# A change to a kernel

A Trainium2 kernel in Tile. Each change is traced through the code before it is run; then its result is given, and at the end why.

## The inputs

The reference program's inputs, by name, type and shape:

~~~text
x: float32 [64, 32, 256]
ctx_1024: float32 [64, 257, 128]
mask_BxS2_bf1: bool [64, 257]
L0_xattn_Wq: float32 [256, 2048]
L0_xattn_Wk: float32 [128, 1024]
L0_xattn_Wv: float32 [128, 1024]
L0_xattn_Wo: float32 [2048, 256]
L0_attn_Wqkv_w: float32 [768, 256]
L0_attn_Wqkv_b: float32 [768]
L0_attn_out_w: float32 [256, 256]
L0_attn_out_b: float32 [256]
L0_ffn_router_w: float32 [64, 256]
L0_ffn_w_gate: float32 [64, 256, 96]
L0_ffn_w_up: float32 [64, 256, 96]
L0_ffn_w_down: float32 [64, 96, 256]
L1_xattn_Wq: float32 [256, 2048]
L1_xattn_Wk: float32 [128, 2048]
L1_xattn_Wv: float32 [128, 2048]
L1_xattn_Wo: float32 [2048, 256]
L1_xattn_gq: float32 [128]
L1_xattn_gk: float32 [128]
L1_attn_wq_codes: float32 [256, 2048]
L1_attn_wq_scales: float32 [8, 2048]
L1_attn_bq: float32 [2048]
L1_attn_wk_codes: float32 [256, 2048]
L1_attn_wk_scales: float32 [8, 2048]
L1_attn_bk: float32 [2048]
L1_attn_wv_codes: float32 [256, 2048]
L1_attn_wv_scales: float32 [8, 2048]
L1_attn_bv: float32 [2048]
L1_attn_wo_codes: float32 [2048, 256]
L1_attn_wo_scales: float32 [64, 256]
L1_attn_bo: float32 [256]
L1_ffn_gate_w: float32 [256, 8]
L1_ffn_fc1_w: float32 [8, 256, 256]
L1_ffn_fc1_b: float32 [8, 256]
L1_ffn_fc2_w: float32 [8, 256, 256]
L1_ffn_fc2_b: float32 [8, 256]
L1_ffn_alpha: float32 [8]
~~~

## The kernel

This version passes the check below. Parts that the changes do not touch are left out, as marked.

~~~python
from contextlib import ExitStack
import concourse.bass as bass
import concourse.tile as tile
from concourse import mybir
from concourse.masks import make_identity
from concourse._compat import with_exitstack
F32 = mybir.dt.float32
FR = mybir.dt.float32r
I32 = mybir.dt.int32
U8 = mybir.dt.uint8
AF = mybir.ActivationFunctionType
ALU = mybir.AluOpType
AX = mybir.AxisListType
PSUM = bass.MemoryType.PSUM
DRAM = bass.MemoryType.DRAM
T, D, B, S = 2048, 256, 64, 32
KV, KVP, CD = 257, 258, 128
H, HD = 16, 128
NT = T // 128
GT = 2
NG = NT // GT
GN = GT * 128
BIG = 1e30
SCALE = float(1.0 / (HD ** 0.5))
EPS = 1e-5
QTB = 6
PB = 2
VOB = 1
HP = 3500
MORE = 2
BADE = "a"
WQ = lambda nc: nc.sync
DQ = lambda nc, k: nc.gpsimd if k == "vo" else nc.sync
GB = 10
GS = 4
XTB = 4
LN1 = 1
QNB = 2
PIPE = 5
UXB = 3
EHE = "a"
ELE = "v"
CCB = 4
NBE = lambda nc: nc.vector
BANKS0 = {"a": 3, "b": 2, "c": 3}
BANKS1 = {"c": 2, "q": 2, "a": 2, "b": 2}
PN = "c"
ATB = 2
VOL = 2
KNB = 2
QTAG = "q"
PTAG = "q"
YTAG = "c"
XTAG = "c"
BANKSB = {"c": 2, "a": 1, "b": 1, "r": 1, "k": 3}
NORM = {"a": "avav", "d": "avav"}
KN_MODE = lambda n, q: "AAAAB"[(n * 4 + q) % 5]
REB = 3
BANKSE = {"a": 2, "b": 2, "c": 3, "f": 1}
BANKSF = {"f": 2, "g": 2, "y": 4}
NF = 3
NR = 2
FPS = 2
GA = 6
C1 = (512, 256)
FILL0 = 5
FILLN = 12
RT = "f"
PFH = 2
PFT = 3
RTN = (1, 1, 1, 1)
E, F, CAP = 64, 96, 64
XW = D + 1 + E
TP = T + CAP
STAGES = ("L0_xattn", "L0_attn", "L0_ffn", "L1_xattn", "L1_attn", "L1_ffn")
class K:
    def __init__(self, ctx, tc, io, out):
        self.ctx, self.tc, self.nc, self.io = ctx, tc, tc.nc, io
        nc = self.nc
        self.const = self.pool(ctx, "const", 1)
        self.dram = ctx.enter_context(tc.tile_pool(name="dram", bufs=1, space=DRAM))
        self.ln = self.pool(ctx, "ln", 2)
        self.ident = self.const.tile([128, 128], F32, name="ident")
        make_identity(nc, self.ident)
        self.mhalf = self.const.tile([128, 32], F32, name="mhalf")
# ... lines 86 to 88 left out
        self.over = self.const.tile([1, 1], I32, name="over")
        self.xs = [io["x"]]
        for i, st in enumerate(STAGES):
# ... lines 92 to 94 left out
            self.xs.append(out if i == len(STAGES) - 1 else self.dram.tile([T, D], F32, name=f"x{i}"))
    def slots(self):
        nc = self.nc
        self.x3 = [self.dram.tile([2 * TP, D], F32, name=f"x3{k}") for k in range(2)]
        self.xbuf = self.dram.tile([1 + E * CAP, XW], F32, name="xbuf")
        self.xbuf1 = [self.dram.tile([1 + 8 * C1[h], D + 1], F32, name=f"xbuf1{h}") for h in range(2)]
        self.ybuf1 = [self.dram.tile([n * GN * 2, D], F32, name=f"ybuf1{h}") for h, n in enumerate((GA, NG - GA))]
    def empty(self, pool):
        nc = self.nc
        z = pool.tile([128, 1 + XW], F32, name="empty", bufs=1)
# ... lines 105 to 116 left out
        def fill(n, after=None):
            if after is not None and todo:
                nc.gpsimd.tensor_scalar(z[:, 1:2], after.bitcast(I32), 0.0, 0.0, ALU.mult, ALU.add)
            for _ in range(min(n, len(todo))):
                d, c = todo.pop(0)
                r, w = d.shape
                nc.sync.dma_start(d, z[:r, c : c + w])
        return fill
    def pool(self, es, name, bufs, side="left"):
        return es.enter_context(self.tc.tile_pool(name=name, bufs=bufs, side=side, reuse_waits="tile"))
    def banks(self, es, name, **tags):
        self.ps = {t: es.enter_context(self.tc.tile_pool(name=f"ps{name}{t}", bufs=n, space=PSUM, reuse_waits="tile")) for t, n in tags.items()}
    def stage(self, nm):
        i = STAGES.index(nm)
        self.src, self.dst = self.xs[i], self.xs[i + 1]
    def load_x(self, g, nm):
        xt = self.ln.tile([128, GT, D], F32, name=f"xt_{nm}{g}", tag="xt", bufs=XTB)
        self.nc.sync.dma_start(xt, self.src[g * GN : (g + 1) * GN, :].rearrange("(t p) d -> p t d", p=128))
        return xt
    def store_x(self, t, x):
        self.nc.sync.dma_start(self.dst[t * 128 : (t + 1) * 128, :], x)
    def psum(self, name, tag):
        return self.ps[tag].tile([128, 512], F32, name=name, tag=tag)
    def mm3(self, out, lh, ll, rh, rl, start, stop):
        ps = [(lh, rh)] + ([(lh, rl)] if rl is not None else []) + ([(ll, rh)] if ll is not None else [])
        for k, (a, b) in enumerate(ps):
            self.nc.tensor.matmul(out, a, b, start=start and k == 0, stop=stop and k == len(ps) - 1)
    def mm3r(self, out, ks):
        n = len(ks)
        for k, (lh, ll, rh, rl) in enumerate(ks):
            self.nc.tensor.matmul(out, lh, rh, start=k == 0, stop=False)
            self.nc.tensor.matmul(out, ll, rh, start=False, stop=False)
        for k, (lh, ll, rh, rl) in enumerate(ks):
            self.nc.tensor.matmul(out, lh, rl, start=False, stop=k == n - 1)
    def gcopy(self, out, src):
        self.nc.gpsimd.tensor_scalar(out, src, 1.0, 0.0, ALU.mult, ALU.add)
    def split(self, hi, lo, src, he="a", le="v"):
        nc = self.nc
        if he == "a":
            nc.scalar.copy(hi, src)
        elif he == "v":
            nc.vector.tensor_copy(hi, src)
        else:
            self.gcopy(hi, src)
        e = nc.vector if le == "v" else nc.gpsimd
        e.tensor_tensor(lo, src, hi.bitcast(F32), ALU.subtract)
    def layernorm(self, xt, nm, xn):
        nc = self.nc
        st = self.ln.tile([128, GT, 6], F32, name=f"st_{nm}", tag="st")
        mv = self.ln.tile([128, GT, 2], F32, name=f"mv_{nm}", tag="mv")
        ve = self.ln.tile([128, GT], F32, name=f"ve_{nm}", tag="ve")
        rs = self.ln.tile([128, GT], F32, name=f"rs_{nm}", tag="rs")
# ... lines 169 to 175 left out
    def transposed(self, nm, xn, tag="c"):
        pt = self.psum(f"pT_{nm}", tag)
        p4 = pt.rearrange("p (c i t) -> p c i t", c=2, i=GT)
        for i in range(GT):
            for c in range(2):
                self.nc.tensor.transpose(p4[:, c, i, :], xn[:, i, c * 128 : (c + 1) * 128], self.ident)
        return pt.rearrange("p (c t) -> p c t", c=2)
    def layernorm_T(self, xt, nm, pool, bufs=1):
        return self.split_T(self.layernorm_of(xt, nm, pool, bufs), nm, pool, bufs)
    def layernorm_of(self, xt, nm, pool, bufs=1):
        xn = pool.tile([128, GT, D], F32, name=f"xn_{nm}", tag="xn", bufs=bufs)
        self.layernorm(xt, nm, xn)
        return xn
    def split_T(self, xn, nm, pool, bufs=1):
        xh = pool.tile([128, 2, GN], FR, name=f"xh_{nm}", tag="xh", bufs=bufs)
        xl = pool.tile([128, 2, GN], FR, name=f"xl_{nm}", tag="xl", bufs=bufs)
        self.split(xh, xl, self.transposed(nm, xn))
        return xh, xl
    def fold0(self, wp, fp):
        nc, io = self.nc, self.io
        wqk_h = wp.tile([128, 2, H, CD], FR, name="wqk_h")
        wqk_l = wp.tile([128, 2, H, CD], FR, name="wqk_l")
        for h4 in range(4):
            wq = fp.tile([128, 4, D], F32, name=f"f0wq{h4}", tag="f0wq")
            wk = fp.tile([128, 2, CD], F32, name=f"f0wk{h4}", tag="f0wk")
# ... lines 201 to 209 left out
    def fold_vo(self, nm, wp, fp, wv_of, wo, tag):
        nc, io = self.nc, self.io
        wvo = tuple(wp.tile([128, H, D], FR, name=f"wvo{nm}_{k}") for k in "hl")
        for h2 in range(8):
            sl = slice(h2 * 2, h2 * 2 + 2)
            o = fp.tile([128, 2, D], F32, name=f"fo{nm}{h2}", tag="fo")
# ... lines 216 to 222 left out
    def mask_bias(self, pool):
        nc = self.nc
        m8 = pool.tile([B, KV], U8, name="m8", bufs=1)
        mb = pool.tile([B, KV], F32, name="mb", bufs=1)
        self.mbias = self.dram.tile([B, KV], F32, name="mbias")
        nc.sync.dma_start(m8, self.io["mask"])
        nc.vector.tensor_scalar(mb, m8, BIG, -BIG, ALU.mult, ALU.add)
        nc.sync.dma_start(self.mbias, mb)
    def vo_last(self, nm, vos, pool, wvo_h, wvo_l, tag):
        nc, io = self.nc, self.io
        raw = pool.tile([128, 512], F32, name=f"cl{nm}", tag="sc")[:, :B]
        chl = pool.tile([128, 512], FR, name=f"clh{nm}", tag="sc")
        ch, cl = chl[:, :B], chl[:, B : 2 * B]
        nc.sync.dma_start(raw, io["ctxL"])
        self.split(ch, cl, raw, he="g", le="g")
        for h2 in range(8):
            vh = pool.tile([128, 512], FR, name=f"vlh{nm}{h2}", tag="hi")
            vl = pool.tile([128, 512], F32, name=f"vll{nm}{h2}", tag="co")
# ... lines 241 to 249 left out
    def xattn_setup(self):
        nc = self.nc
        self.pl = [self.const.tile([128, 48], F32, name=f"pl{i}") for i in range(2)]
        self.m_b = self.const.tile([48, 4], F32, name="m_b")
        nc.sync.dma_start(self.m_b, self.io["m_b"])
    def q_tiles(self, nm, g, f):
        return [tuple(self.xp.tile([128, 4, 8, 32], FR, name=f"q{k}{nm}{g}{i}{f}", tag="qt" + k, bufs=QTB) for k in "hl")
                for i in range(GT)]
    def q_store(self, qt, h2, pt):
        src = pt.rearrange("p (h i b q) -> p i h b q", h=2, i=GT, b=4)
        for i in range(GT):
            hi, lo = (a[:, :, (h2 % 4) * 2 : (h2 % 4) * 2 + 2, :].rearrange("p b h q -> p h b q") for a in qt[h2 // 4][i])
            self.split(hi, lo, src[:, i])
# ... lines 263 to 276 left out
    def xattn_tile(self, nm, t, i, cur, nxt, wvo_h, wvo_l, vos, vol):
        xt, step, softmax = cur
        x, qt = xt[:, i, :], step.qt
        nc, io, pool, late = self.nc, self.io, self.xp, self.xlate
        vo = late.tile([48, 4, D], FR, name=f"vo{nm}{t}", tag="vo", bufs=VOB)
# ... lines 282 to 284 left out
        p3 = pl.rearrange("p (b c r) -> p b c r", b=4, c=4)
        ath = [late.tile([128, H // 2, 128], FR, name=f"ath{nm}{t}{f}", tag="ath", bufs=ATB) for f in range(2)]
        atl = [late.tile([128, H // 2, 128], FR, name=f"atl{nm}{t}{f}", tag="atl", bufs=ATB) for f in range(2)]
        pls = late.tile([128, 4, 4], F32, name=f"pls{nm}{t}", tag="pls", bufs=2)
        plh = late.tile([128, 4, 4], FR, name=f"plh{nm}{t}", tag="plh", bufs=2)
        for j in range(4):
            b = t * 4 + j
            cc = pool.tile([128, 2 * KVP + 4 * CD], FR, name=f"cc{nm}{b}", tag="cc", bufs=CCB)
            cTh, cTl = (cc[:, k * KVP : (k + 1) * KVP] for k in range(2))
            cNh, cNl = (cc[:, 2 * KVP + k * 2 * CD : 2 * KVP + (k + 1) * 2 * CD].rearrange("p (k c) -> p k c", k=2) for k in range(2))
            if nm == "a" or not self.ccd:
                cT = pool.tile([128, KVP], F32, name=f"cT{nm}{b}", tag="cT", bufs=2)
                cN = pool.tile([128, 2, CD], F32, name=f"cN{nm}{b}", tag="cN", bufs=2)
# ... lines 298 to 305 left out
            P = late.tile([128, 4, KVP], F32, name=f"P{nm}{b}", tag="P", bufs=PB)
            mx = pool.tile([128, 4], F32, name=f"mx{nm}{b}", tag="mx", bufs=3)
            sm = pool.tile([128, 4], F32, name=f"sm{nm}{b}", tag="sm", bufs=3)
            rc = pool.tile([128, 4], F32, name=f"rc{nm}{b}", tag="rc", bufs=3)
# ... lines 310 to 326 left out
            for k in range(2):
                pth = late.tile([128, 512], FR, name=f"pth{nm}{b}{k}", tag="pth", bufs=2)
                ptl = late.tile([128, 512], FR, name=f"ptl{nm}{b}{k}", tag="ptl", bufs=2)
# ... lines 330 to 353 left out
        pm = late.tile([48, 4, 4, 32], FR, name=f"pm{nm}{t}", tag="pm", bufs=1)
# ... lines 355 to 363 left out
    def L0_xattn(self):
        nc, tc = self.nc, self.tc
        self.stage("L0_xattn")
        self.ccd = [self.dram.tile([128, 2 * KVP + 4 * CD], F32, name=f"ccd{b}") for b in range(B)]
        with ExitStack() as es:
# ... lines 369 to 371 left out
            with ExitStack() as e2:
                fp = self.pool(e2, "f0", 2, "right")
                wqk_h, wqk_l = self.fold0(wq, fp)
                def wv_of(h2):
                    v = fp.tile([128, 1, CD], F32, name=f"f0wv{h2}", tag="f0wv")
                    nc.sync.dma_start(v, self.io["L0_WvT"][:, h2 : h2 + 1, :])
                    return v
# ... lines 379 to 382 left out
            def softmax(b):
                mb = self.xp.tile([128, KV], F32, name=f"mb0{b}", tag="mb", bufs=2)
                nc.sync.dma_start(mb, self.mbias[b : b + 1, :].broadcast_to([128, KV]))
                def f(ch, ps, P, mx, sm):
                    nc.vector.tensor_tensor_reduce(P, ps[:, :KV], mb, -SCALE, BIG / 128, ALU.add, ALU.min, accum_out=mx)
                    nc.scalar.activation(P, P, AF.Exp, bias=mx, scale=-1.0, accum_out=sm)
                return f
# ... lines 390 to 392 left out
                def step(h2):
                    if h2 % 4 == 0:
                        step.qt.append(self.q_tiles("a", g, h2 // 4))
                    pt = self.psum(f"q0{g}{h2}", "c")
                    for i in range(2):
                        for c in range(2):
                            self.mm3(pt[:, i * GN : (i + 1) * GN], wqk_h[:, c, h2 * 2 + i, :], wqk_l[:, c, h2 * 2 + i, :],
                                     xh[:, c, :], xl[:, c, :], c == 0, c == 1)
                    self.q_store(step.qt, h2, pt)
# ... lines 402 to 405 left out
            vos = self.dram.tile([B, 4, 3, 4 * D], F32, name="vosa")
# ... lines 407 to 409 left out
    def load_split(self, pool, tmp, nm, src, shape, he="g", le="g", parts=1, bufs=None, tag="ld_raw"):
        hi = pool.tile(shape, FR, name=nm + "_hi", tag=nm + "_hi", bufs=bufs)
        lo = pool.tile(shape, FR, name=nm + "_lo", tag=nm + "_lo", bufs=bufs)
        step = shape[1] // parts
        for p in range(parts):
            raw = tmp.tile([shape[0], step] + shape[2:], F32, name=f"{nm}_raw{p}", tag=tag)
            sl = slice(p * step, (p + 1) * step)
            self.nc.sync.dma_start(raw, src[:, sl, :])
            self.split(hi[:, sl, :], lo[:, sl, :], raw, he=he, le=le)
        return hi, lo
    def L0_attn(self, es):
        nc, tc, io = self.nc, self.tc, self.io
        AD = 16
        asc = float(1.0 / AD ** 0.5)
        if True:
            wp = self.pool(es, "aw", 1, "right")
            with ExitStack() as e2:
                tmp = self.pool(e2, "awt", 2, "right")
                wh, wl = self.load_split(wp, tmp, "L0a_W", io["L0a_W"], [128, 2, 3 * D], parts=2)
                oh, ol = self.load_split(wp, tmp, "L0a_O", io["L0a_O"], [128, 2, D])
            ap = self.pool(es, "ap", 2, "right")
            bqk = wp.tile([128, 4], F32, name="bqk")
            bv = wp.tile([128, D], F32, name="bv0")
            bo = wp.tile([128, D], F32, name="bo0")
            mk = wp.tile([128, 8], F32, name="mk8")
            mv = wp.tile([128, 4], F32, name="mk4")
            nc.sync.dma_start(bqk, io["L0a_bqk"])
            nc.sync.dma_start(bv, io["L0a_bv"].broadcast_to([128, D]))
            nc.sync.dma_start(bo, io["L0a_bo"].broadcast_to([128, D]))
            nc.sync.dma_start(mk, io["m_8"])
            nc.sync.dma_start(mv, io["m_4"])
            def group(g):
# ... lines 442 to 444 left out
                qk = ap.tile([128, 4, GN], F32, name=f"qk{g}", tag="qk")
                for f2 in range(2):
                    pt = self.psum(f"pqk{g}{f2}", "c")
                    for j in range(2):
                        f = f2 * 2 + j
                        for c in range(2):
                            self.mm3(pt[:, j * GN : (j + 1) * GN], wh[:, c, f * 128 : (f + 1) * 128],
                                     wl[:, c, f * 128 : (f + 1) * 128], xh[:, c, :], xl[:, c, :], c == 0, c == 1)
                        nc.scalar.activation(qk[:, f, :], pt[:, j * GN : (j + 1) * GN], AF.Identity, bias=bqk[:, f : f + 1])
                for i in range(GT):
                    t = g * GT + i
                    ts = slice(i * 128, (i + 1) * 128)
                    pv = self.psum(f"pv{t}", "c")
                    for c in range(2):
                        self.mm3(pv[:, :D], xh[:, c, ts], xl[:, c, ts], wh[:, c, 2 * D :], wl[:, c, 2 * D :], c == 0, c == 1)
                    v = ap.tile([128, D], F32, name=f"v{t}", tag="v")
                    nc.vector.tensor_tensor(v, pv[:, :D], bv, ALU.add)
                    vd = self.dram.tile([4, 32, D], F32, name=f"vd{t}", tag="vd", bufs=4)
                    nc.sync.dma_start(vd.rearrange("b k d -> (b k) d"), v)
                    vr = ap.tile([128, 4, D], F32, name=f"vr{t}", tag="vr")
                    for r in range(4):
                        nc.sync.dma_start(vr[r * 32 : (r + 1) * 32], vd.rearrange("b k d -> k b d"))
                    vb = ap.tile([128, 4, 4, 4, AD], F32, name=f"vb{t}", tag="vb")
                    nc.gpsimd.tensor_tensor(
                        vb.rearrange("p b c h d -> p (b c) h d"),
                        vr.rearrange("p b (c h d) -> p (b c) h d", c=4, h=4),
                        mv.unsqueeze(1).unsqueeze(3).broadcast_to([128, 16, 4, AD]), ALU.mult)
                    qb = ap.tile([128, 2, 4, 8, 32], F32, name=f"qb{t}", tag="qb")
                    for c in range(2):
                        e = nc.gpsimd if c == 0 else nc.vector
                        e.tensor_tensor(
                            qb[:, c], qk[:, c, ts].rearrange("p (b q) -> p b q", b=4).unsqueeze(2).broadcast_to([128, 4, 8, 32]),
                            mk.unsqueeze(1).unsqueeze(3).broadcast_to([128, 4, 8, 32]), ALU.mult)
                    ps = self.psum(f"as{t}", "a")
                    p3 = ps.rearrange("p (n k) -> p n k", k=32)
                    for b in range(4):
                        for ch in range(4):
                            c, hf = ch // 2, ch % 2
                            nc.tensor.matmul(
                                p3[:, b * 4 + ch, :], qb[:, c, b, hf * 4 : hf * 4 + 4, :].rearrange("p h q -> p (h q)"),
                                qk[:, 2 + c, i * 128 + b * 32 : i * 128 + b * 32 + 32], start=True, stop=True)
                    mx = ap.tile([128, 16], F32, name=f"amx{t}", tag="amx")
                    sm = ap.tile([128, 16], F32, name=f"asm{t}", tag="asm")
                    rc = ap.tile([128, 16], F32, name=f"arc{t}", tag="arc")
                    P = ap.tile([128, 16, 32], F32, name=f"aP{t}", tag="aP")
                    PT = ap.tile([128, 16, 32], F32, name=f"aPT{t}", tag="aPT")
                    nc.vector.tensor_reduce(mx, p3, AX.X, ALU.max)
                    nc.vector.tensor_tensor(P, p3, mx.unsqueeze(2).broadcast_to([128, 16, 32]), ALU.subtract)
                    nc.scalar.activation(P, P, AF.Exp, scale=asc)
# ... lines 494 to 505 left out
                    ah = ap.tile([128, 2, 128], FR, name=f"ah{t}", tag="ah")
                    al = ap.tile([128, 2, 128], FR, name=f"al{t}", tag="al")
# ... lines 508 to 516 left out
    def L0_router(self, es, keep):
        nc, tc, io = self.nc, self.tc, self.io
        BF = mybir.dt.bfloat16
        if True:
# ... lines 521 to 523 left out
            self.off = keep.tile([128, 1], F32, name="off")
            rtok = rp.tile([128, NT], F32, name="rtok0")
            nc.sync.dma_start(self.off, io["off"])
            nc.sync.dma_start(rtok, io["rtok0"])
            rw = rp.tile([128, 2, E], F32, name="rw")
            nc.sync.dma_start(rw, io["router_T"])
            ecol = rp.tile([128, E], F32, name="ecol")
            nc.sync.dma_start(ecol, io["ecol"].broadcast_to([128, E]))
            ut32 = rp.tile([128, 128], F32, name="ut32")
            nc.sync.dma_start(ut32, io["ut"])
            ut = rp.tile([128, 128], BF, name="ut")
            on = rp.tile([128, 128], BF, name="on")
            nc.vector.tensor_copy(ut, ut32)
            nc.gpsimd.memset(on, 1.0)
            M = rp.tile([128, NT, E], BF, name="M")
            def group(g, xt):
                X = r2.tile([128, GT, XW], F32, name=f"xn_c{g}", tag="xnf")
                xn = X[:, :, :D]
                self.layernorm(xt, f"c{g}", xn)
                self.gcopy(X[:, :, D], rtok[:, g * GT : (g + 1) * GT])
                xT = r2.tile([128, 2, GN], F32, name=f"xT_c{g}", tag="xTf")
                nc.scalar.copy(xT, self.transposed(f"c{g}", xn, "r"))
                for i in range(GT):
                    t = g * GT + i
                    pl = self.psum(f"rl{t}", "r")
                    for c in range(2):
                        nc.tensor.matmul(pl[:, :E], xT[:, c, i * 128 : (i + 1) * 128], rw[:, c, :], start=c == 0, stop=c == 1)
                    l8 = r2.tile([128, 8], F32, name=f"l8{t}", tag="l8")
                    nb = r2.tile([128, 1], F32, name=f"nb{t}", tag="nbr")
                    sm = r2.tile([128, 1], F32, name=f"rs{t}", tag="rsm")
                    s = r2.tile([128, E], F32, name=f"sc{t}", tag="scr")
                    s2 = r2.tile([128, E], F32, name=f"s2{t}", tag="s2r")
                    m8 = r2.tile([128, 8], F32, name=f"m8{t}", tag="m8r")
                    nc.vector.max(l8, pl[:, :E])
                    nc.vector.tensor_scalar(nb, l8[:, 0:1], -1.0, None, ALU.mult)
                    nc.scalar.activation(s, pl[:, :E], AF.Exp, bias=nb, accum_out=sm)
                    nc.vector.reciprocal(sm, sm)
                    nc.vector.tensor_scalar(s, s, sm, None, ALU.mult)
                    nc.vector.max(m8, s)
                    nc.vector.match_replace(s2, m8, s, -1.0)
                    nc.vector.tensor_scalar(M[:, t, :], s2, 0.0, None, ALU.is_lt)
                    nc.vector.tensor_reduce(nb, m8, AX.X, ALU.add)
                    nc.vector.tensor_scalar(nb, nb, 1e-20, None, ALU.add)
                    nc.vector.reciprocal(nb, nb)
                    nc.vector.tensor_scalar(X[:, i, D + 1 :], s, nb, None, ALU.mult)
                    pp = self.psum(f"rp{t}", "r")
                    for u in range(t):
                        nc.tensor.matmul(pp[:, :E], on, M[:, u, :], start=u == 0, stop=False)
                    nc.tensor.matmul(pp[:, :E], ut, M[:, t, :], start=t == 0, stop=True)
                    V = r2.tile([128, E], F32, name=f"V{t}", tag="Vr")
                    pe = r2.tile([128, E], F32, name=f"pe{t}", tag="per")
                    d8 = r2.tile([128, 8], F32, name=f"d8{t}", tag="d8r")
                    si = r2.tile([128, 8], F32, name=f"si{t}", tag="sir")
                    sii = r2.tile([128, 8], I32, name=f"sii{t}", tag="siir")
                    nc.vector.scalar_tensor_tensor(V, pp[:, :E], float(CAP), M[:, t, :], ALU.is_lt, ALU.mult)
                    nc.vector.tensor_tensor(pe, pp[:, :E], ecol, ALU.add)
                    nc.vector.tensor_tensor(pe, pe, V, ALU.mult)
                    nc.vector.max(d8, pe)
                    nc.vector.tensor_scalar(si, d8, 0.5, 16384.0, ALU.is_lt, ALU.mult)
                    nc.vector.tensor_tensor(sii, si, d8, ALU.add)
                    for k in range(8):
                        d = nc.gpsimd.indirect_dma_start(
                            xbuf, bass.IndirectOffsetOnAxis(ap=sii[:, k : k + 1].bitcast(mybir.dt.uint32), axis=0), X[:, i, :], None,
                            bounds_check=E * CAP, oob_is_err=False)
                        tc.declare_no_dep(d.ins, group="scatter", reason="each row is one token's")
                        tc.add_to_no_dep_group("scatter", d.ins)
            return group
    def L0_experts(self, es):
        nc, tc, io = self.nc, self.tc, self.io
        xbuf = self.xbuf
        if True:
            r2 = self.pool(es, "re", REB, "right")
            for e4 in range(E // 4):
                wgu = r2.tile([128, 4, 2, 2 * F], F32, name=f"wgu{e4}", tag="wgu")
                wd = r2.tile([F, 4, D], F32, name=f"wd{e4}", tag="wd")
                nc.sync.dma_start(wgu, io["w_gu"][:, e4 * 4 : e4 * 4 + 4])
                nc.sync.dma_start(wd, io["w_down"][:, e4 * 4 : e4 * 4 + 4])
                xb = r2.tile([128, 2, XW], F32, name=f"xb{e4}", tag="xb")
                ri = r2.tile([128, 2], I32, name=f"ri{e4}", tag="ri")
                ws = r2.tile([128, 2], F32, name=f"ws{e4}", tag="ws")
# ... lines 604 to 609 left out
                yb = r2.tile([128, 2, D], F32, name=f"yb{e4}", tag="yb")
                xbT = r2.tile([128, 2, 2, 128], F32, name=f"xbT{e4}", tag="xbT")
# ... lines 612 to 623 left out
                hm = r2.tile([128, 2, F], F32, name=f"hm{e4}", tag="hm")
# ... lines 625 to 629 left out
                hT = r2.tile([F, 2, 128], F32, name=f"hT{e4}", tag="hT")
# ... lines 631 to 641 left out
    def L0_sum(self, pool, g):
        nc = self.nc
        xt = self.load_x(g, "c2")
        rows = lambda x, r0: x[r0 + g * GN : r0 + (g + 1) * GN, :].rearrange("(t p) d -> p t d", p=128)
        for k, src in enumerate((rows(self.x3[0], TP), rows(self.x3[1], 0), rows(self.x3[1], TP))):
            xb = pool.tile([128, GT, D], F32, name=f"xs{g}{k}", tag="xs")
            nc.sync.dma_start(xb, src)
            nc.gpsimd.tensor_tensor(xt, xt, xb, ALU.add)
        return xt
    def knorm(self, pool):
        nc, io = self.nc, self.io
        NB = (B * KV + 1023) // 1024
        self.knd = [self.dram.tile([H, 1024], F32, name=f"knd{i}") for i in range(NB)]
        eps = pool.tile([128, 1], F32, name="keps", bufs=1)
        nc.gpsimd.memset(eps, EPS)
        wh, wl = self.load_split(pool, pool, "L1_Wk", io["L1_Wk"], [128, 4, 512], parts=4, bufs=1, tag="kr")
        KB = 6
        for nb in range(NB):
            n0 = nb * 1024
            nk = min(1024, B * KV - n0)
            if nb % KB == 0:
                kb = min(KB, NB - nb)
                ssa = pool.tile([128, KB, H, 8], F32, name=f"kss{nb}", tag="kss", bufs=2)
# ... lines 665 to 667 left out
            for hf in range(2):
# ... lines 669 to 671 left out
                raw = pool.tile([128, 512], F32, name=f"kr{nb}{hf}", tag="kr")
                ch = pool.tile([128, 512], FR, name=f"kh{nb}{hf}", tag="kh")
                cl = pool.tile([128, 512], FR, name=f"kl{nb}{hf}", tag="kl")
                nc.sync.dma_start(raw[:, :w], io["ctxT"][:, n0 + hf * 512 : n0 + hf * 512 + w])
                self.split(ch[:, :w], cl[:, :w], raw[:, :w], he="g", le="g")
                for n in range((w + 127) // 128):
                    m = min(128, w - n * 128)
                    sl = slice(n * 128, n * 128 + m)
                    for q in range(4):
                        pk = self.psum(f"pk{nb}{hf}{n}{q}", "k")
                        self.mm3(pk[:m], ch[:, sl], cl[:, sl], wh[:, q, :], wl[:, q, :], True, True)
                        sq = pool.tile([128, 512], F32, name=f"sq{nb}{hf}{n}{q}", tag="sq", bufs=3)
# ... lines 684 to 697 left out
            if nb % KB == kb - 1:
# ... lines 699 to 701 left out
                for k in range(kb):
                    pt = self.psum(f"pkt{nb}{k}", "k")
                    nc.tensor.transpose(pt[:, :128], ssa[:, k].rearrange("p h n -> p (h n)"), self.ident)
                    kt = pool.tile([128, 128], F32, name=f"kt{nb}{k}", tag="kt")
                    nc.vector.tensor_copy(kt, pt[:, :128])
                    nc.sync.dma_start(self.knd[nb - kb + 1 + k].rearrange("h (n k) -> (h n) k", n=8), kt)
    def fold1(self, w1, fp):
        nc, io = self.nc, self.io
        self.wk1 = (w1.tile([128, H, CD], FR, name="wk1_h"), w1.tile([128, H, CD], FR, name="wk1_l"))
        self.wq1 = self.dram.tile([8, 128, 2, 2, 256], F32, name="wq1")
        gg = w1.tile([128, 2], F32, name="gg")
        nc.sync.dma_start(gg, io["L1_g"])
        nc.vector.tensor_tensor(gg[:, 0:1], gg[:, 0:1], gg[:, 1:2], ALU.mult)
        for h2 in range(8):
            sl = slice(h2 * 2, h2 * 2 + 2)
            qr = fp.tile([128, 2, 256], F32, name=f"qr1{h2}", tag="qr1")
            qs = fp.tile([128, 2, 2, 256], F32, name=f"qs1{h2}", tag="qs1")
# ... lines 719 to 721 left out
            kr = fp.tile([128, 2, CD], F32, name=f"kr1{h2}", tag="kr1")
# ... lines 723 to 725 left out
        def wv_of(h2):
            v = fp.tile([128, 2, CD], F32, name=f"f1wv{h2}", tag="f1wv")
            nc.sync.dma_start(v, io["L1_WvT"][:, h2 * 2 : h2 * 2 + 2, :])
            return v
        self.wvo1 = self.fold_vo("1", w1, fp, wv_of, "L1_Wo", "r")
        self.vos1 = self.dram.tile([B, 4, 3, 4 * D], F32, name="vosd")
        for _ in self.vo_last("d", self.vos1, fp, *self.wvo1, "r"):
            pass
    def L1_xattn(self, source):
        nc, tc, io = self.nc, self.tc, self.io
        self.stage("L1_xattn")
        with ExitStack() as es:
# ... lines 738 to 741 left out
            ones = xp.tile([128, 2], F32, name="ones", bufs=1)
            nc.gpsimd.memset(ones, 1.0)
            wkh, wkl = self.wk1
            def softmax_of(qn):
                def softmax(b):
                    kn = self.xlate.tile([128, 4, KVP], F32, name=f"kn{b}", tag="kn", bufs=KNB)
# ... lines 748 to 756 left out
                    def f(ch, ps, P, mx, sm):
                        nc.vector.tensor_tensor_reduce(P, ps[:, :KV], kn[:, ch, :KV], qn[:, ch, b % 8 : b % 8 + 1], -BIG, ALU.mult, ALU.max,
                                                       accum_out=mx)
                        nb = xp.tile([128, 1], F32, name=f"nb1{b}{ch}", tag="nb", bufs=4)
                        NBE(nc).tensor_scalar(nb, mx, -1.0, 0.0, ALU.mult, ALU.add)
                        nc.scalar.activation(P, P, AF.Exp, bias=nb, accum_out=sm)
# ... lines 763 to 767 left out
            def prep(g):
                xt = xts.pop(g)
                xh, xl = self.layernorm_T(xt, f"d{g}", xp, LN1)
                qn = xp.tile([128, 4, 8], F32, name=f"qn{g}", tag="qn")
                def step(h2):
# ... lines 773 to 776 left out
                    wq = xp.tile([128, 2, 2, 256], FR, name=f"wq{g}{h2}", tag="wq")
# ... lines 778 to 783 left out
                    qh = xp.tile([128, 2, GN], FR, name=f"qnh{g}{h2}", tag="qnh", bufs=QNB)
                    ql = xp.tile([128, 2, GN], FR, name=f"qnl{g}{h2}", tag="qnl", bufs=QNB)
                    sq = xp.tile([128, 8, 2, 32], F32, name=f"sq1{g}{h2}", tag="sq1", bufs=QNB)
# ... lines 787 to 803 left out
    def L1_attn_weights(self, pool):
        nc, io = self.nc, self.io
        self.wd = {(nm, h4): self.dram.tile([128, 2, 512], F32, name=f"wd{nm}{h4}") for nm in "qkvo" for h4 in range(4)}
        bad = pool.tile([128, 32], F32, name="bad", bufs=1)
        n = 0
        for h4 in range(4):
            for nm in "qkvo":
                for c in range(2):
                    co = pool.tile([128, 512], F32, name=f"co{nm}{h4}{c}", tag="co")
                    sc = pool.tile([128, 512], F32, name=f"sc{nm}{h4}{c}", tag="sc")
                    hi = pool.tile([128, 512], FR, name=f"hi{nm}{h4}{c}", tag="hi")
# ... lines 815 to 833 left out
        b1 = pool.tile([128, 1], F32, name="bad1", bufs=1)
        on = pool.tile([128, 1], F32, name="bado", bufs=1)
# ... lines 836 to 840 left out
        self.inexact = self.const.tile([1, 1], I32, name="inexact")
        nc.vector.tensor_copy(self.inexact, pt[0:1, 0:1])
    def L1_attn(self, exact, ffn=None, fill=iter(())):
        nc, tc, io = self.nc, self.tc, self.io
        self.stage("L1_attn")
        with ExitStack() as es:
# ... lines 847 to 850 left out
            bb = wp.tile([128, 2, H], F32, name="bb")
# ... lines 852 to 854 left out
            W = {}
            for h4 in range(4):
                for nm in "qkvo":
                    src = self.wd[nm, h4]
                    hi = wp.tile([128, 2, 512], FR, name=f"m{nm}h{h4}")
# ... lines 860 to 862 left out
                    else:
                        lo = wp.tile([128, 2, 512], FR, name=f"m{nm}l{h4}")
                        co = ap.tile([128, 2, 512], F32, name=f"mco{nm}{h4}", tag="co")
# ... lines 866 to 870 left out
            bo = wp.tile([128, D], F32, name="bo1")
            nc.sync.dma_start(bo, io["L1a_bo"].broadcast_to([128, D]))
            bv = wp.tile([128, H * HD], F32, name="bv1")
            nc.scalar.dma_start(bv, io["L1a_bv"].broadcast_to([128, H * HD]))
            PTb = [wp.tile([128, GT, 4, 4, 32], F32, name=f"PTb{i}") for i in range(2)]
# ... lines 876 to 879 left out
            for g in range(NG):
# ... lines 881 to 885 left out
                for h4 in range(4):
# ... lines 887 to 894 left out
                    for r, nm in enumerate("qk"):
                        wh, wl = W[nm, h4]
                        t = ap.tile([128, 4, GN], F32, name=f"m{nm}{g}{h4}", tag=f"m{nm}T")
# ... lines 898 to 907 left out
                    v = ap.tile([128, GT, 512], F32, name=f"mv{g}{h4}", tag="mvv")
# ... lines 909 to 924 left out
                    mx = ap.tile([128, 8], F32, name=f"mmx{g}{h4}", tag="mmx")
                    sm = ap.tile([128, 8], F32, name=f"msm{g}{h4}", tag="msm")
                    P = ap.tile([128, 8, 32], F32, name=f"mP{g}{h4}", tag="mP")
                    PT = ap.tile([128, GT, 4, 32], F32, name=f"mPT{g}{h4}", tag="mPT")
# ... lines 929 to 940 left out
                    for i in range(GT):
# ... lines 942 to 945 left out
                        ah = ap.tile([128, 4, 128], FR, name=f"mah{g}{h4}{i}", tag="mah")
                        al = ap.tile([128, 4, 128], FR, name=f"mal{g}{h4}{i}", tag="mal")
# ... lines 948 to 964 left out
    def L1_router(self, wp, ap):
        nc, tc, io = self.nc, self.tc, self.io
        BF = mybir.dt.bfloat16
        NE = 8
        gw = wp.tile([128, 2, NE], F32, name="gw")
        al = wp.tile([128, NE], F32, name="al8")
        ecol = wp.tile([128, 2, NE], F32, name="ecol1")
        rtok = wp.tile([128, NT, 2], F32, name="rtok")
        ut32 = wp.tile([128, 128], F32, name="ut132")
        ut = wp.tile([128, 128], BF, name="ut1")
        on = wp.tile([128, 128], BF, name="on1")
        M = wp.tile([128, NT, NE], BF, name="M1")
        ov = wp.tile([1, 2, NE], F32, name="ov")
# ... lines 978 to 984 left out
        def group(g, xt):
            X = ap.tile([128, GT, 2, D + 1], F32, name=f"X{g}", tag="X1")
# ... lines 987 to 990 left out
            xT = ap.tile([128, 2, GN], F32, name=f"xT_f{g}", tag="xTf", bufs=1)
            nc.scalar.copy(xT, self.transposed(f"f{g}", X[:, :, 0, 1:], RT))
            for i in range(GT):
# ... lines 994 to 1000 left out
                m8 = ap.tile([128, 8], F32, name=f"gm{t}", tag="gm")
                nb = ap.tile([128, 1], F32, name=f"gn{t}", tag="gn")
                sm = ap.tile([128, 1], F32, name=f"gz{t}", tag="gz")
                s = ap.tile([128, NE], F32, name=f"gs{t}", tag="gs")
                s2 = ap.tile([128, NE], F32, name=f"gt{t}", tag="gt")
                w = ap.tile([128, NE], F32, name=f"gw{t}", tag="gw")
# ... lines 1007 to 1022 left out
                V = ap.tile([128, NE], F32, name=f"gV{t}", tag="gV")
                pe = ap.tile([128, NE], F32, name=f"ge{t}", tag="ge")
                d8 = ap.tile([128, 8], F32, name=f"gd{t}", tag="gd")
                si = ap.tile([128, 2], F32, name=f"gi{t}", tag="gi")
                sii = ap.tile([128, 2], I32, name=f"gii{t}", tag="gii")
# ... lines 1028 to 1041 left out
                if t == u1 - 1:
# ... lines 1043 to 1046 left out
                    if hf:
                        os_ = wp.tile([1, 1], F32, name="os")
# ... lines 1049 to 1051 left out
    def expert_weights(self, e, pool, tmp, tag, bufs, he="g", le="g"):
        nc, io = self.nc, self.io
        raw = tmp.tile([128, 4, D], F32, name=f"er{tag}{e}", tag="eraw")
        wh = pool.tile([128, 4, D], FR, name=f"eh{tag}{e}", tag="eh" + tag, bufs=bufs)
        wl = pool.tile([128, 4, D], FR, name=f"el{tag}{e}", tag="el" + tag, bufs=bufs)
        b2 = pool.tile([128, D], F32, name=f"eb{tag}{e}", tag="eb" + tag, bufs=bufs)
# ... lines 1058 to 1064 left out
    def expert(self, hf, e, W, up, tags, uxb=None):
        nc, tc = self.nc, self.tc
        wh, wl, b2 = W() if callable(W) else W
        C = C1[hf]
        N, NM = C // 128, max(C1) // 128
        nm = f"{hf}{e}"
        xb = up.tile([128, NM, D + 1], F32, name=f"ux{nm}", tag="ux", bufs=uxb)[:, :N]
        nc.sync.dma_start(xb, self.xbuf1[hf][1 + e * C : 1 + (e + 1) * C, :].rearrange("(n p) d -> p n d", p=128))
        ri = up.tile([128, NM], I32, name=f"ui{nm}", tag="ui")[:, :N]
        nc.vector.tensor_copy(ri, xb[:, :, 0])
        xh = up.tile([128, 2, NM * 128], FR, name=f"uh{nm}", tag="uh")[:, :, :C]
        xl = up.tile([128, 2, NM * 128], FR, name=f"ul{nm}", tag="ul")[:, :, :C]
# ... lines 1077 to 1083 left out
        hf_ = up.tile([128, 2, NM * 128], F32, name=f"uf{nm}", tag="uf")[:, :, :C]
        hh = up.tile([128, 2, NM * 128], FR, name=f"uhh{nm}", tag="uhh")[:, :, :C]
        hl = up.tile([128, 2, NM * 128], FR, name=f"uhl{nm}", tag="uhl")[:, :, :C]
# ... lines 1087 to 1095 left out
        y = up.tile([128, NM, D], F32, name=f"uy{nm}", tag="uy")[:, :N]
# ... lines 1097 to 1113 left out
    def L1_combine(self, up, g):
        nc = self.nc
        hf, r0 = g // GA, g % GA * GN * 2
        xt = self.load_x(g, "g")
        Y = up.tile([128, GT, 2, D], F32, name=f"Y{g}", tag="Y")
        q = (nc.sync, nc.scalar)
        q[g % 2 if g >= GA else 0].dma_start(Y, self.ybuf1[hf][r0 : r0 + GN * 2, :].rearrange("(i p k) d -> p i k d", i=GT, k=2))
        for i in range(GT):
            t = g * GT + i
            for k in range(2):
                nc.vector.scalar_tensor_tensor(xt[:, i, :], Y[:, i, k, :], self.w2[:, t, k : k + 1], xt[:, i, :], ALU.mult, ALU.add)
            q[(g + i) % 2 if g >= GA else 0].dma_start(self.dst[t * 128 : (t + 1) * 128, :], xt[:, i, :])
    def L1_attn_ffn(self, exact):
        nc, io = self.nc, self.io
        NE = 8
        with ExitStack() as es:
            kp = self.pool(es, "fk", 1, "right")
            self.w2 = kp.tile([128, NT, 2], F32, name="w2")
            self.b1 = kp.tile([128, NE, 2], F32, name="b1")
            nc.sync.dma_start(self.b1, io["fc1_b"])
            nf, nr = (NF, NR) if exact else (0, 0)
            W = {}
            if exact:
                fp = self.pool(es, "fu", 1, "right")
                def fill():
                    for e in range(nr):
                        W[e] = self.expert_weights(e, kp, fp, "r", nr)
                        yield
                    while self.group <= GA:
                        yield
                    for e in range(NE - nf, NE):
                        yield from self.expert(0, e, lambda e=e: self.expert_weights(e, fp, fp, "s", 1), fp, "fff")
# ... lines 1146 to 1159 left out
                def weights(e):
                    if e not in W:
                        W[e] = self.expert_weights(e, wp, tmp, f"p{e}", 1, he=EHE, le=ELE)
                    return W[e]
# ... lines 1164 to 1176 left out
    def L1_ffn(self):
        nc, tc, io = self.nc, self.tc, self.io
        NE = 8
        self.stage("L1_ffn")
        with ExitStack() as es:
# ... lines 1182 to 1186 left out
            gw = wp.tile([128, 2, NE], F32, name="gw")
            b1 = wp.tile([128, NE, 2], F32, name="b1")
            b2 = wp.tile([NE, D], F32, name="b2")
            al = wp.tile([128, NE], F32, name="al8")
# ... lines 1191 to 1194 left out
            for g in range(NG):
                xn = ap.tile([128, GT, D], F32, name=f"xn_f{g}", tag="xnf")
# ... lines 1197 to 1199 left out
                xT = ap.tile([128, 2, GN], F32, name=f"xT_f{g}", tag="xTf")
                xh = ap.tile([128, 2, GN], FR, name=f"xh_f{g}", tag="xhf")
                xl = ap.tile([128, 2, GN], FR, name=f"xl_f{g}", tag="xlf")
                nc.scalar.copy(xT, pT)
                self.split(xh, xl, xT, he="g", le="v")
                cb = ap.tile([128, GT, NE], F32, name=f"cb{g}", tag="cb")
                for i in range(GT):
# ... lines 1207 to 1210 left out
                    m8 = ap.tile([128, 8], F32, name=f"gm{t}", tag="gm")
                    nb = ap.tile([128, 1], F32, name=f"gn{t}", tag="gn")
                    s = ap.tile([128, NE], F32, name=f"gs{t}", tag="gs")
                    s2 = ap.tile([128, NE], F32, name=f"gt{t}", tag="gt")
# ... lines 1215 to 1230 left out
                    cT = ap.tile([NE, 128], F32, name=f"gcT{t}", tag="gcT")
# ... lines 1232 to 1235 left out
                for e in range(NE):
# ... lines 1237 to 1241 left out
                    hf = ap.tile([128, 2, GN], F32, name=f"hf{g}{e}", tag="hf")
                    hh = ap.tile([128, 2, GN], FR, name=f"hh{g}{e}", tag="hh")
                    hl = ap.tile([128, 2, GN], FR, name=f"hl{g}{e}", tag="hl")
# ... lines 1245 to 1323 left out
        def source(g):
            self.stage("L1_xattn")
            if ffn:
                self.src = self.x3[0][:T, :]
            r = self.L0_sum(gp, g) if ffn else self.load_x(g, "d")
            if xattn:
                self.stage("L1_xattn")
            return r
        return source
@with_exitstack
def kern(ctx: ExitStack, tc: tile.TileContext, io, out):
    K(ctx, tc, io, out).run()
def layout(i):
    import numpy as np
    c = np.ascontiguousarray
    ctx = i["ctx_1024"]
    ctxT = np.zeros((CD, B * KV + 2), np.float32)
    ctxT[:, : B * KV] = ctx.reshape(B * KV, CD).T
    return {
# ... lines 1343 to 1345 left out
        "ctxL": c(ctx[:, 256, :].T),
        "mask": c(i["mask_BxS2_bf1"]).view(np.uint8),
        "m_b": (np.arange(48)[:, None] // 12 == np.arange(4)[None, :]).astype(np.float32),
        "L0a_W": c(i["L0_attn_Wqkv_w"].T.reshape(2, 128, 3 * D).transpose(1, 0, 2)),
        "L0a_O": c(i["L0_attn_out_w"].T.reshape(2, 128, D).transpose(1, 0, 2)),
        "L0a_bqk": c(i["L0_attn_Wqkv_b"][: 2 * D].reshape(4, 128).T),
        "L0a_bv": c(i["L0_attn_Wqkv_b"][2 * D :].reshape(1, D)),
        "L0a_bo": c(i["L0_attn_out_b"].reshape(1, D)),
        "m_8": (np.arange(128)[:, None] // 16 == np.arange(8)[None, :]).astype(np.float32),
        "m_4": (np.arange(128)[:, None] // 32 == np.arange(4)[None, :]).astype(np.float32),
        "router_T": c(i["L0_ffn_router_w"].T.reshape(2, 128, 64).transpose(1, 0, 2)),
        "ecol": (np.arange(64) * 64 + 1).astype(np.float32).reshape(1, 64),
        "off": np.where(np.arange(128) < 64, 0, TP).astype(np.float32).reshape(128, 1),
        "rtok0": (np.arange(NT)[None, :] * 128 + np.arange(128)[:, None]).astype(np.float32),
        "rdum": (T + np.arange(128) % CAP).astype(np.float32).reshape(128, 1),
        "ecol1": np.stack([np.arange(8) * c1 + 1 for c1 in C1]).astype(np.float32).reshape(1, 16),
# ... lines 1362 to 1389 left out
def build(arrays):
    import concourse.bacc as bacc
    nc = bacc.Bacc("TRN2", target_bir_lowering=False, num_devices=1)
    io = {k: nc.dram_tensor(f"in_{k}_dram", a.shape, mybir.dt.from_np(a.dtype), kind="ExternalInput").ap()
          for k, a in arrays.items()}
    out = nc.dram_tensor("out_0_dram", (B, S, D), F32, kind="ExternalOutput").ap()
    with tile.TileContext(nc, schedule_with_timeline_sim=True) as tc:
        kern(tc, io, out.rearrange("b s d -> (b s) d"))
    return nc
def kernel(**inputs):
    import numpy as np
    from concourse.bass_utils import run_bass_kernel_spmd
    arrays = layout({k: np.asarray(v) for k, v in inputs.items()})
    nc = build(arrays)
    r = run_bass_kernel_spmd(nc, [{f"in_{k}_dram": a for k, a in arrays.items()}], core_ids=[0])
    return r.results[0]["out_0_dram"]
~~~

## The check

Each version is built for the chip and then run in the instruction-level simulator with its race detector on. The run must end, and the outputs must be finite and agree with the reference within bounds. A version can fail by a data race, a semaphore race, a deadlock, NaN or inf, wrong values, a read of memory that it has not written, or a refusal by the build. The simulator fills memory that was never written with NaN and refuses most reads of bytes that still belong to an earlier tile. Tile gives a tile its slot at its first write; tiles of one tag take their slots in the order in which the code first writes them, while other ready work may be reordered; a deadlock over slots is found when the kernel is built.

## Change 1, to the kernel above

~~~diff
--- before.py
+++ after.py
@@ -431,12 +431,12 @@
             bqk = wp.tile([128, 4], F32, name="bqk")
             bv = wp.tile([128, D], F32, name="bv0")
             bo = wp.tile([128, D], F32, name="bo0")
-            mk = wp.tile([128, 8], F32, name="mk8")
+            mk = wp.tile([128, 2], F32, name="mk2")
             mv = wp.tile([128, 4], F32, name="mk4")
             nc.sync.dma_start(bqk, io["L0a_bqk"])
             nc.sync.dma_start(bv, io["L0a_bv"].broadcast_to([128, D]))
             nc.sync.dma_start(bo, io["L0a_bo"].broadcast_to([128, D]))
-            nc.sync.dma_start(mk, io["m_8"])
+            nc.sync.dma_start(mk, io["m_2"])
             nc.sync.dma_start(mv, io["m_4"])
             def group(g):
                 self.stage("L0_attn")
@@ -451,6 +451,9 @@
                             self.mm3(pt[:, j * GN : (j + 1) * GN], wh[:, c, f * 128 : (f + 1) * 128],
                                      wl[:, c, f * 128 : (f + 1) * 128], xh[:, c, :], xl[:, c, :], c == 0, c == 1)
                         nc.scalar.activation(qk[:, f, :], pt[:, j * GN : (j + 1) * GN], AF.Identity, bias=bqk[:, f : f + 1])
+                qm = ap.tile([128, 2, 2, GN], F32, name=f"qm{g}", tag="qm")
+                for r in range(2):
+                    nc.gpsimd.tensor_scalar(qm[:, :, r, :], qk[:, 0:2, :], mk[:, r : r + 1], 1.0, ALU.mult, ALU.mult)
                 for i in range(GT):
                     t = g * GT + i
                     ts = slice(i * 128, (i + 1) * 128)
@@ -469,20 +472,14 @@
                         vb.rearrange("p b c h d -> p (b c) h d"),
                         vr.rearrange("p b (c h d) -> p (b c) h d", c=4, h=4),
                         mv.unsqueeze(1).unsqueeze(3).broadcast_to([128, 16, 4, AD]), ALU.mult)
-                    qb = ap.tile([128, 2, 4, 8, 32], F32, name=f"qb{t}", tag="qb")
-                    for c in range(2):
-                        e = nc.gpsimd if c == 0 else nc.vector
-                        e.tensor_tensor(
-                            qb[:, c], qk[:, c, ts].rearrange("p (b q) -> p b q", b=4).unsqueeze(2).broadcast_to([128, 4, 8, 32]),
-                            mk.unsqueeze(1).unsqueeze(3).broadcast_to([128, 4, 8, 32]), ALU.mult)
                     ps = self.psum(f"as{t}", "a")
                     p3 = ps.rearrange("p (n k) -> p n k", k=32)
                     for b in range(4):
-                        for ch in range(4):
-                            c, hf = ch // 2, ch % 2
-                            nc.tensor.matmul(
-                                p3[:, b * 4 + ch, :], qb[:, c, b, hf * 4 : hf * 4 + 4, :].rearrange("p h q -> p (h q)"),
-                                qk[:, 2 + c, i * 128 + b * 32 : i * 128 + b * 32 + 32], start=True, stop=True)
+                        ks = slice(i * 128 + b * 32, i * 128 + b * 32 + 32)
+                        for h in range(H):
+                            r, o = h % 8 // 2 * 32, h % 4 * 32
+                            nc.tensor.matmul(p3[o : o + 32, b * 4 + h // 4, :], qm[r : r + 32, h // 8, h % 2, ks], qk[r : r + 32, 2 + h // 8, ks],
+                                             start=True, stop=True, tile_position=(r, o))
                     mx = ap.tile([128, 16], F32, name=f"amx{t}", tag="amx")
                     sm = ap.tile([128, 16], F32, name=f"asm{t}", tag="asm")
                     rc = ap.tile([128, 16], F32, name=f"arc{t}", tag="arc")
@@ -1351,7 +1348,7 @@
         "L0a_bqk": c(i["L0_attn_Wqkv_b"][: 2 * D].reshape(4, 128).T),
         "L0a_bv": c(i["L0_attn_Wqkv_b"][2 * D :].reshape(1, D)),
         "L0a_bo": c(i["L0_attn_out_b"].reshape(1, D)),
-        "m_8": (np.arange(128)[:, None] // 16 == np.arange(8)[None, :]).astype(np.float32),
+        "m_2": (np.arange(128)[:, None] // 16 % 2 == np.arange(2)[None, :]).astype(np.float32),
         "m_4": (np.arange(128)[:, None] // 32 == np.arange(4)[None, :]).astype(np.float32),
         "router_T": c(i["L0_ffn_router_w"].T.reshape(2, 128, 64).transpose(1, 0, 2)),
         "ecol": (np.arange(64) * 64 + 1).astype(np.float32).reshape(1, 64),
~~~

### Trace

1. The diff, hunk by hunk.
- Hunk 1: `mk` shrinks from [128, 8] to [128, 2] in pool `wp` and is loaded from `io["m_2"]`.
- Hunk 2: new tile `qm` [128, 2, 2, GN], tag "qm", pool `ap` (2 bufs); two GpSimd `tensor_scalar` per group read `qk[:, 0:2, :]` and the pointer scalar `mk[:, r : r + 1]`.
- Hunk 3: `qb` and its two `tensor_tensor` per token tile go. The 16 full-array matmuls become 64 matmuls of K=32, M=32, N=32 with `tile_position=(r, o)`, all into `p3`, a view of the one PSUM tile `ps`, tag "a".
- Hunk 4: `layout` replaces "m_8" with "m_2", shape [128, 2].

2. The mask. `p // 16 % 2 == r` gives column 0 = 1 on partitions 0-15, 32-47, 64-79, 96-111 and column 1 = 1 on 16-31, 48-63, 80-95, 112-127. Shape and dtype match `mk`. The printed code has no other reader of "m_8" or `mk`; lines 442 to 444, 494 to 505 and 508 to 516 of `L0_attn` are left out.

3. Who writes `qm` before it is read? For r = 0, 1, `qm[:, :, r, :]` is [128, 2, 256] and `qk[:, 0:2, :]` is [128, 2, 256]. The two instructions cover the tile. `qk[:, 0]` and `qk[:, 1]` come from the activation at f = 0, 1, earlier in the same group. All operands are SBUF, so GpSimd's lack of a PSUM port does not matter. The form resembles `gcopy`, with a per-partition scalar in place of the first constant. Its GpSimd neighbours are the two halves of `qm`, disjoint bytes on the same partitions, and the `vb` multiply, which shares no tile with them. `mk` is written by a DMA that Tile orders before the read. Closed by `for r in range(2)`.

4. Space and slots. `qm` is 2·2·256·4 = 4096 B per partition, 8 KiB for two bufs. `qb` was 2·4·8·32·4 = 8192 B, 16 KiB for two. SBUF use falls. `qm{g}` is read only by matmuls of group g, so slot g % 2 frees before group g + 2 needs it, with no cycle. PSUM tiles are unchanged.

5. Are the values the same? Old: slot `b*4 + ch`, output partition (h' · 32 + q), head `hf*4 + h'` of half c, so global head h = c·8 + hf·4 + h' = ch·4 + h'. New: slot `b*4 + h // 4`, partition offset `h % 4 * 32`, half `h // 8`. These agree. Head h % 8 lives on partitions (h % 8)·16 to +16. The strip r = `h % 8 // 2 * 32` holds it, and mask column `h % 2` selects the lower or upper 16. `ks` equals the old `ts` slice at b. By hand, for b = 0:
- h=0: r=0, o=0, slot 0; h=1: r=0, o=32, slot 0
- h=2: r=32, o=64, slot 0; h=3: r=32, o=96, slot 0
- h=4: r=64, o=0, slot 1; h=5: r=64, o=32, slot 1
- h=6: r=96, o=64, slot 1; h=7: r=96, o=96, slot 1
- h=8: r=0, o=0, slot 2, half 1; h=15: r=96, o=96, slot 3.

For b = 3, h = 15 the slot is 15, columns 480-511. Every (quadrant, slot) of the 4 × 16 is written once, so `tensor_reduce(mx, p3, ...)` reads no unwritten byte. The arithmetic is equivalent.

6. Is the tile position legal? The Trainium skill, "TensorE: Matmul & The Clock Gate", states that the row position must equal the start partition of both SBUF operands and the column position the start partition of the PSUM output, at 0, 32, 64 or 96. Both `qm[r : r + 32, ...]` and `qk[r : r + 32, ...]` start at r, and `p3[o : o + 32, ...]` starts at o. All four values are in the allowed set. The same page carries a remark on a hardware bug in quadrant 3 of the `xbus_sel` table, yet reports a measured 4×4 packing. No printed rule refuses these operands.

7. Written-bits. Each matmul has `start=True, stop=True`. It clears the bits of its bank × quadrant and overwrites its own 32 columns. Data of earlier slots stays, and nothing accumulates. Closed by `start=True` on every matmul.

8. Do two row tiles write one bank × quadrant? `ps` is [128, 512] fp32, 2048 B per partition, one bank. From step 5:
- quadrant 0 (o=0): h=0, 4, 8, 12 from row tiles 0, 64, 0, 64
- quadrant 1 (o=32): h=1, 5, 9, 13 from row tiles 0, 64, 0, 64
- quadrant 2 (o=64): h=2, 6, 10, 14 from row tiles 32, 96, 32, 96
- quadrant 3 (o=96): h=3, 7, 11, 15 from row tiles 32, 96, 32, 96.

So h=0 at tile (0, 0) and h=4 at tile (64, 0) write the same bank and quadrant, columns 0-31 and 32-63, from different row tiles.

9. Is anything ordering them? The Trainium skill, "PSUM — Partial Sum Buffer", quotes the vendor that column tiles may share a bank on disjoint partitions but different row tiles may not access one bank at the same time, and that software has to synchronise them. It reports that two such writes into one bank × quadrant raise the collision error at four or more fp32 columns; here there are 32. Disjoint columns do not help. The TensorE page cited in step 6 states that matmuls start and end in program order, but that tiles at different positions run concurrently, starting about 4 ns apart. Between h=0 and h=4 stand three matmuls on tiles (0,32), (32,64), (32,96), none sharing a sub-array with either. Program order therefore does not mean h=0 has finished when h=4 starts. Tile gives two TensorE instructions queue order only, which does not suffice across row tiles. The loop has no wait, drain or separate PSUM tile per row tile. Under the stricter per-bank reading, h=1 (row 0) and h=2 (row 32) already conflict. The old loop used the full array, one row tile, so the hazard is new. It arises at g=0, i=0, b=0.

10. Removed block. The `qb` writes made TensorE wait on GpSimd and VectorE once per token tile, and those engines waited on `qk` and `mk`. Now TensorE waits on `qm` and on `qk[:, 2:4]`, which Tile tracks. The cross-engine read of `ps` by VectorE remains ordered after the score matmuls.

11. Weighing. Mask, coverage, indices, space and written-bits close. The one fault in the printed lines is the unordered writes from different row tiles into the single bank of `ps`, present on every schedule and on the first token tile. A refusal at build, for the shared bank or a tile at 96, would come earlier but rests on builder behaviour that the lines do not show. A simulator that serialises matmuls and ignores row tiles would give right values. The forecast is a PSUM bank conflict reported as a race, at the score matmuls of t = 0.

Verdict before the run: it fails with a data race (chance of passing: 17 in 100).

### Result

The version failed with a data race.

~~~text
PsumBankConflict: PSUM bank conflict (core 0): PE WRITE(as0_8554) and the earlier PE WRITE(as0_8554) both use PSUM bank 2, partitions 0-31, and nothing orders them: the earlier instruction is PE instruction #3420 and engine PE is only synchronized with PE instructions through #3407. PSUM collision: two Tensor Engine matmuls from different row tiles (stationary operands at SBUF partitions 0 and 64, tiling mode 32x32) write the same PSUM bank quadrant (partitions 0-31 and 0-31) without ordering. The PE array runs different row tiles of one tiling mode concurrently; on trn2 this is NRT error 1004 (PSUM_COLLISION) at 4 or more fp32 columns per matmul and silently wrong sums at 1-2 columns.
Prior Instruction I-8555 :  PE Matmult wait:S[Pool_49]>=542 out=[dt.float32@as0_8554_set:[[512, 32], [1, 32]]] in=[dt.float32@qk0_8502_set+512:[[1024, 32], [1, 32]], dt.float32@qm0_8533_set:[[1024, 32], [1, 32]]] start_tensor_calc=True stop_tensor_calc=True tile_size=(32, 32) tile_position=(0, 0) 
Current Instruction I-8559 :  PE Matmult out=[dt.float32@as0_8554_set+32:[[512, 32], [1, 32]]] in=[dt.float32@qk0_8502_set+66048:[[1024, 32], [1, 32]], dt.float32@qm0_8533_set+65536:[[1024, 32], [1, 32]]] start_tensor_calc=True stop_tensor_calc=True tile_size=(32, 32) tile_position=(64, 0) 
~~~

## Trying a fix

Steps 8 and 9 found it: I-8555 at (0, 0) is h=0, and I-8559 at (64, 0) is h=4; both write bank 2, partitions 0-31. PE instruction #3420 is unordered, synchronisation reaching only #3407. Permuting q/k heads gives each quadrant one row tile without more banks.

~~~diff
--- before.py
+++ after.py
@@ -478,7 +478,7 @@
                         ks = slice(i * 128 + b * 32, i * 128 + b * 32 + 32)
                         for h in range(H):
-                            r, o = h % 8 // 2 * 32, h % 4 * 32
-                            nc.tensor.matmul(p3[o : o + 32, b * 4 + h // 4, :], qm[r : r + 32, h // 8, h % 2, ks], qk[r : r + 32, 2 + h // 8, ks],
-                                             start=True, stop=True, tile_position=(r, o))
+                            o = h % 4 * 32
+                            nc.tensor.matmul(p3[o : o + 32, b * 4 + h // 4, :], qm[o : o + 32, h // 8, h % 8 // 4, ks], qk[o : o + 32, 2 + h // 8, ks],
+                                             start=True, stop=True, tile_position=(o, o))
                     mx = ap.tile([128, 16], F32, name=f"amx{t}", tag="amx")
                     sm = ap.tile([128, 16], F32, name=f"asm{t}", tag="asm")
@@ -1337,4 +1337,6 @@
     ctxT = np.zeros((CD, B * KV + 2), np.float32)
     ctxT[:, : B * KV] = ctx.reshape(B * KV, CD).T
+    qp = np.arange(3 * D)
+    qp[: 2 * D] = qp[: 2 * D].reshape(4, 2, 4, 16).transpose(0, 2, 1, 3).reshape(-1)
     return {
         "x": c(i["x"]).reshape(T, D),
@@ -1344,7 +1346,7 @@
         "mask": c(i["mask_BxS2_bf1"]).view(np.uint8),
         "m_b": (np.arange(48)[:, None] // 12 == np.arange(4)[None, :]).astype(np.float32),
-        "L0a_W": c(i["L0_attn_Wqkv_w"].T.reshape(2, 128, 3 * D).transpose(1, 0, 2)),
+        "L0a_W": c(i["L0_attn_Wqkv_w"][qp].T.reshape(2, 128, 3 * D).transpose(1, 0, 2)),
         "L0a_O": c(i["L0_attn_out_w"].T.reshape(2, 128, D).transpose(1, 0, 2)),
-        "L0a_bqk": c(i["L0_attn_Wqkv_b"][: 2 * D].reshape(4, 128).T),
+        "L0a_bqk": c(i["L0_attn_Wqkv_b"][qp[: 2 * D]].reshape(4, 128).T),
         "L0a_bv": c(i["L0_attn_Wqkv_b"][2 * D :].reshape(1, D)),
         "L0a_bo": c(i["L0_attn_out_b"].reshape(1, D)),
~~~

Quadrant o now receives only row tile o: within each half, head hf*4+h sits at strip h, sub-strip hf, selected by mask column h%8//4. Output slots and quadrants stay, so softmax and V keep their head order; V columns are unpermuted. No bank or tile is added. The risks are a left-out reader of the old q/k order, unlikely, and a per-bank conflict rule; the message names only quadrants, and h=2 after h=1 passed. Chance of passing: 88 in 100.

The patched version passed the check.

The pass confirms that with one row tile per quadrant the score matmuls raise no report, and that the permuted `L0a_W` and `L0a_bqk` keep the values in bounds; it was not run on a chip. The patch cures the reported collision without adding a wait. It uses four tile positions instead of eight, giving up pairs such as (0, 0) and (0, 32). That no left-out line needs the old q/k order was a guess the pass supports.

## Why change 1 failed

The rule, from the message and the Trainium skill, "PSUM — Partial Sum Buffer": different row tiles of one tiling mode run concurrently, so their writes into one bank quadrant need an order that the queue does not give. A chip is harmed too, since these matmuls write 32 columns. In the kernel above the score matmuls read and wrote all 128 partitions, so one full-array tile wrote the bank.

The trace in hindsight. Steps 8 and 9 decided it, and both hold: the table named the colliding pair, and nothing ordered it. The refusal at build that step 11 kept open did not occur, and the simulator does model row tiles. The per-bank reading in step 9 (h=1 against h=2) was not reported, and the patched version still writes one bank from different row tiles, on different quadrants; the vendor sentence quoted there is stricter than the check, so the pass does not settle those writes for a chip. The first run stopped at the race, so it did not test the values of step 5. The patched version passed with another assignment of heads to strips, which tests the mask, the two `tensor_scalar` writes of `qm`, and the output offsets and slots that the step lists, but not its strips `r` or its mask column `h % 2`.

To carry over. When a change splits a matmul into tiles with `tile_position` that write one PSUM tile, tabulate row position against output bank and quadrant for every trip. Two row positions of one tiling mode on one bank quadrant with only queue order between them can collide, even on disjoint columns.
